# A change to a kernel

A Trainium2 kernel in raw Bass. Each change is traced through the code before it is run; then its result is given, and at the end why.

## The inputs

From the reference program:

~~~python
kernel_name = 'mk_decoder_preln_d1_seqx_r4_4040d3'
~~~

The reference program's inputs, by name, type and shape:

~~~text
x: float32 [16, 128, 256]
ctx_1024: float32 [16, 128, 256]
L0_attn_w_q: float32 [256, 256]
L0_attn_w_k: float32 [256, 256]
L0_attn_w_v: float32 [256, 256]
L0_xattn_Wq: float32 [8, 128, 256]
L0_xattn_bq: float32 [8, 128]
L0_xattn_Wk: float32 [8, 128, 256]
L0_xattn_bk: float32 [8, 128]
L0_xattn_Wv: float32 [8, 128, 256]
L0_xattn_bv: float32 [8, 128]
L0_xattn_Wc: float32 [256, 1024]
L0_xattn_bc: float32 [256]
L0_ffn_rw1: float32 [256, 256]
L0_ffn_rb1: float32 [256]
L0_ffn_rw2: float32 [256, 8]
L0_ffn_rb2: float32 [8]
L0_ffn_ew1: float32 [8, 256, 512]
L0_ffn_eb1: float32 [8, 512]
L0_ffn_ew2: float32 [8, 512, 256]
L0_ffn_eb2: float32 [8, 256]
~~~

## The kernel

This version passes the check below. Parts that the changes do not touch are left out, as marked.

~~~python
from contextlib import ExitStack
import numpy as np
import concourse.bass as bass
from concourse import mybir
F32 = mybir.dt.float32
F16 = mybir.dt.float16
BF16 = mybir.dt.bfloat16
U32 = mybir.dt.uint32
I32 = mybir.dt.int32
ALU = mybir.AluOpType
ACT = mybir.ActivationFunctionType
AX = mybir.AxisListType.X
P = 128
B, L, D = 16, 128, 256
GB = 4
G = B // GB
# ... lines 17 to 21 left out
E, HID = 8, 512
MC = HID // P
# ... lines 24 to 27 left out
DOWN = 1.0 / (UP * UP)
MID = 16.0
MID_DOWN = 1.0 / (MID * UP)
ATTN_SCALE = DOWN * DOWN / float(D) ** 0.5
ROW = 2 * D + 2 * E
def bc(ap, shape):
    return ap.to_broadcast(shape)
class Room:
    def __init__(self, ap):
        self.ap, self.at = ap, 0
    def take(self, a, b):
        view = self.ap[:, self.at:self.at + a * b].rearrange("p (a b) -> p a b", a=a)
        self.at += a * b
        assert self.at <= self.ap.shape[1]
        return view
    def cells(self, n, dt=F32):
        words = -(-n * (2 if dt is F16 else 4) // 4)
        view = self.ap[:, self.at:self.at + words]
        self.at += words
        assert self.at <= self.ap.shape[1]
        return view if dt is F32 else view.bitcast(dt)
    def grid(self, a, b, dt=F32):
        return self.cells(a * b, dt).rearrange("p (a b) -> p a b", a=a)
SLOTS = 3
STEPS = 6
LAG = 3
# ... lines 54 to 59 stand in the diff
FULL = -(-(OLD * L * 2 - E * (P - 1)) // P)
REST = (B * L * 2 - FULL * P + E * (P - 1)) // P
assert FULL + REST == TILES
WORDS_FULL = -(-FULL // STEPS)
WORDS = WORDS_FULL - (-REST // STEPS)
JO, JN = 2 * OLD, 2 * GB
FAR = 16384
SKIP = 8192
RW = ROW // 2
CONSTS = (("before", P), ("iota_p", P), ("iota_t", TILES), ("steps", B), ("less", E * E), ("token", B), ("iota8", E),
          ("ident", P), ("octal", STEPS))
def column(t):
    return t if t < FULL else t - FULL + WORDS_FULL * STEPS
def decoder(nc, a, out):
# ... lines 74 to 78 left out
    picked = nc.dram_tensor("picked", [2 * B * L, D], F32, kind="Internal").ap()
    base = nc.dram_tensor("resid", [B * L, D], F32, kind="Internal").ap()
    split = nc.dram_tensor("split", [P, PARTS, MC, 2, D], F16, kind="Internal").ap()
    with ExitStack() as ctx:
        def sb(name, shape, dt=F32):
            return ctx.enter_context(nc.sbuf_tensor(name, shape, dt))
# ... lines 85 to 88 left out
        eidx, dc, identh = sb("eidx", [P, B, 2]), sb("dc", [P, sum(n for _, n in CONSTS)]), sb("identh", [P, P], F16)
        up_f, up, down = (sb("up_f", [P, E, KC * HID]), sb("up", [P, E, MC, 2, D], F16), sb("down", [P, E, MC, 2, D], F16))
        row = sb("row", [P, GB, ROW], F16)
        ge, gs, g1, g2 = (sb(n, [P, GB]) for n in ("ge", "gs", "g1", "g2"))
        m1, m2 = sb("m1", [P, GB, E]), sb("m2", [P, GB, E])
        room, cols = Room(dc), {}
        for name, n in CONSTS:
            cols[name] = room.cells(n)
        before, iota_p, iota_t, steps, less, token, iota8, ident, octal = (cols[k] for k, _ in CONSTS)
        room = Room(up_f[:].rearrange("p e n -> p (e n)").bitcast(F16))
        w2h, w2l = room.take(KC, 3072), room.take(KC, 3072)
        w1h, w1l = room.take(KC, 768), room.take(KC, 768)
        r1h, r1l = sb("r1h", [P, KC, D], F16), sb("r1l", [P, KC, D], F16)
        wch, wcl = sb("wch", [P, H, D], F16), sb("wcl", [P, H, D], F16)
        rw2s = sb("rw2s", [P, KC, E])
        rb1s, rb1half = sb("rb1s", [P, KC]), sb("rb1half", [P, KC])
        rb2s = sb("rb2s", [P, E])
        bias = sb("bias", [P, 3 * H])
        bcs = sb("bcs", [P, D])
        cst = sb("cst", [P, 2 * P + 5 * P])
        cosT = cst[:, 0:P]
        sinT = cst[:, P:2 * P]
        masks = sb("masks", [P, 5, P], BF16)
        identb = sb("identb", [P, P], BF16)
        still = sb("still", [P, TOK], F16)
        nhalf = sb("nhalf", [P, GB])
        room = Room(up[:, 0:E // 2].rearrange("p e m k d -> p (e m k d)").bitcast(F32))
        cg = room.take(KC, TOK)
        qr, kr, v1 = room.take(KC, TOK), room.take(KC, TOK), room.take(GB, D)
        xn = sb("xn", [P, GB, D])
        room = Room(up[:, E // 2:E].rearrange("p e m k d -> p (e m k d)"))
        xTh, xTl, cTh, cTl = (room.take(KC, TOK) for _ in range(4))
        nh, nl = (room.take(GB, D) for _ in range(2))
        stats, mv = sb("stats", [P, GB, 6]), sb("mv", [P, GB, 2])
        veps, rstd, rstd_up = sb("veps", [P, GB]), sb("rstd", [P, GB]), sb("rstd_up", [P, GB])
        rope = sb("rope", [P, 4, TOK])
        small = sb("small", [P, 2 * GB * P + GB * D])
        room = Room(small)
        p1, pT1, xg = room.take(GB, P), room.take(GB, P), room.take(GB, D)
        mx1, nm1, sum1, inv1 = (sb(n, [P, GB]) for n in ("mx1", "nm1", "sum1", "inv1"))
        room = Room(down[:].rearrange("p e m k d -> p (e m k d)").bitcast(F32))
        kT, qT = room.take(H, TOK), room.take(H, TOK)
        v2 = sb("v2", [P, GB, H * DH])
        p2, pn2, pT2 = (sb(n, [P, 2, 4, P]) for n in ("p2", "pn2", "pT2"))
        nm2, sum2, inv2 = (sb(n, [P, 2, 4]) for n in ("nm2", "sum2", "inv2"))
        outs = sb("outs", [P, B * D])
        room = Room(outs)
        oTh, oTl = (room.cells(2 * H * P, F16).rearrange("p (s h t) -> p s h t", s=2, h=H) for _ in range(2))
        x1, x2 = room.take(GB, D), room.take(GB, D)
        rTh, rTl = sb("rTh", [P, KC, TOK], F16), sb("rTl", [P, KC, TOK], F16)
        xb, th = rope[:, 0:2, :], rope[:, 2:4, :]
        lg, mx8 = sb("lg", [P, GB, E]), sb("mx8", [P, GB, E])
        ix8 = sb("ix8", [P, GB, E], U32)
        gd = sb("gd", [P, GB])
        ixf = sb("ixf", [P, GB, 2])
        raws, halved = sb("raws", [P, 2 * MC * D]), sb("halved", [P, 2 * MC * 2 * D], F16)
        raw = [raws[:, k * MC * D:(k + 1) * MC * D].rearrange("p (m d) -> p m d", m=MC) for k in range(2)]
        halves = [halved[:, k * MC * 2 * D:(k + 1) * MC * 2 * D].rearrange("p (m k d) -> p m k d", m=MC, k=2)
# ... lines 147 to 155 left out
        tpA, tpB, pj0, pj1, sc0, sc1, ov, op = (
            bank(n) for n in ("tpA", "tpB", "pj0", "pj1", "sc0", "sc1", "ov", "op"))
# ... lines 158 to 194 left out
        row_out, base_out, up_hi, up_lo = (sem(n) for n in ("row_out", "base_out", "up_hi", "up_lo"))
        up_in, split_up_in, split_in = sem("up_in"), sem("split_up_in"), sem("split_in")
        spare_in, spare_hi, spare_lo = [sem(f"spare_in{q}") for q in range(3)], sem("spare_hi"), sem("spare_lo")
        room = Room(small)
        hot_old, hot_new = room.cells(2 * OLD * E), room.cells(2 * GB * E)
        both = room.grid(B, E, F16)
        over, mixed = room.grid(E, B), room.grid(E, E)
        place_old, place_new, rest = room.grid(OLD, E), room.grid(GB, E), room.grid(OLD, E)
        later = room.grid(OLD, E)
        slot, sloti, ti, ri = room.cells(JO + JN), room.cells(JO + JN, I32), room.cells(JO + JN, I32), room.cells(JO + JN, I32)
        tf, rf = room.cells(JO + JN, F16), room.cells(JO + JN)
        sign, signed = room.cells(B), room.cells(JO + JN)
        inv, mag, size, isneg, iszero, dsum = (room.cells(REST) for _ in range(6))
        texp, digits = room.cells(WORDS * STEPS), room.grid(WORDS, STEPS)
        packed = room.cells(WORDS)
        below = room.grid(REST, E)
# ... lines 211 to 218 stand in the diff
        pick = room.cells(E * P, F16)
        hot_t = room.cells((JO + JN) * REST)
        placed = room.cells(2 * B * E)
        room = Room(cst)
        got = [room.cells(RW, U32) for _ in range(SLOTS)]
        room = Room(up_f[:, E // 2:E].rearrange("p e n -> p (e n)"))
        hT = [room.grid(MC, P) for _ in range(BANKS)]
        hTh = [room.grid(MC, P, F16) for _ in range(SLOTS)]
        hTl = [room.grid(MC, P, F16) for _ in range(SLOTS)]
        xt = [room.grid(4, P, F16) for _ in range(SLOTS)]
        room = Room(wch[:].rearrange("p h d -> p (h d)").bitcast(F32))
        ys = [room.cells(D) for _ in range(SLOTS)]
        resid = v2[:].rearrange("p b n -> p (b n)").rearrange("p (b d) -> p b d", b=B)
        z0 = up_f[:, 0:E // 2].rearrange("p e n -> p (e n)").rearrange("p (b d) -> p b d", b=B)
        z1 = outs[:].rearrange("p (b d) -> p b d", b=B)
        beforeh, onesh, iotah = (sb(n, [P, P], F16) for n in ("beforeh", "onesh", "iotah"))
        gate = [sb(f"gate{s}", [P, 1]) for s in range(GATES)]
# ... lines 236 to 242 stand in the diff
        RANK_NEW, TABLE_NEW = USE + 8, USE + 9
        small_in, b2_hi, b2_lo, b2_lo_in = (sem(n) for n in ("small_in", "b2_hi", "b2_lo", "b2_lo_in"))
        chain, counted, hot_t_done, pay_done, lanes_done = (
            sem(n) for n in ("chain", "counted", "hot_t_done", "pay_done", "lanes_done"))
        idx_done, dst_done, texp_done, packed_done = (sem(n) for n in ("idx_done", "dst_done", "texp_done", "packed_done"))
        gathered = [sem(f"gathered{s}") for s in range(SLOTS)]
        scattered = [sem(f"scattered{s}") for s in range(SLOTS)]
        tp_full, tp_free, gated = sem("tp_full"), sem("tp_free"), sem("gated")
        h_full, h_kept, ht_full, silu_done, h_hi, h_lo = (
            sem(n) for n in ("h_full", "h_kept", "ht_full", "silu_done", "h_hi", "h_lo"))
        y_full, y_free, y_part = sem("y_full"), sem("y_free"), sem("y_part")
        z0_in, z1_in = ([sem(f"z{k}_in{g}") for g in range(G)] for k in range(2))
        early_done, out_done = sem("early_done"), sem("out_done")
        summed, fin_done, resid_in = sem("summed"), sem("fin_done"), sem("resid_in")
        picked_t = picked.rearrange("(k g p b) d -> k g p b d", k=2, b=GB, g=G)
        out_t = out.rearrange("b p d -> (b p) d").rearrange("(g p b) d -> g p b d", b=GB, g=G)
        block = ctx.enter_context(nc.Block())
        @block.sync
        def _(sp):
# ... lines 262 to 279 left out
            sp.sem_inc(base_out, 16)
# ... lines 281 to 301 left out
            for r in range(G - 1):
# ... lines 303 to 308 left out
                sp.dma_start(base_t[r], x2[:]).then_inc(base_out, 16)
# ... lines 310 to 338 left out
            sp.dma_start(base_t[G - 1], x2[:]).then_inc(base_out, 16)
            sp.wait_ge(base_out, 16 * G + 16)
            sp.dma_start(resid.rearrange("p (g b) d -> p g b d", b=GB),
                         base.rearrange("(g p b) d -> p g b d", b=GB, g=G)).then_inc(resid_in, 16)
            sp.wait_ge(early_done, 1)
            def scattered_for(k):
                n = sp.value_load(early_i[0:1, k:k + 1], min_val=16, max_val=16 * (TILES // SLOTS))
                for s in range(SLOTS):
                    sp.wait_ge(scattered[s], n)
            scattered_for(0)
            for g in range(G):
                sp.dma_start(z0[:, g * GB:(g + 1) * GB], picked_t[0, g]).then_inc(z0_in[g], 16)
# ... lines 351 to 360 stand in the diff
            pool.memset(nhalf[:], -0.5).then_inc(nhalf_set, 1)
            pool.memset(euler[:], 2.718281828459045).then_inc(nhalf_set, 1)
            pool.wait_ge(nhalf_set, 2)
            def power(k, n, bs=slice(0, GB)):
                pool.wait_ge(ln[k]["var"], n + 1)
                pool.tensor_tensor(rstd[:, bs], veps[:, bs], nhalf[:, bs], ALU.pow).then_inc(ln[k]["pow"], 1)
            def front(g, r=None):
                for i, dst in enumerate((qr, kr)):
                    pool.wait_ge(pj_free[0], PJ * g + i + 1)
                    pool.wait_ge(pj_free[1], PJ * g + i + 1)
                    if r is not None:
                        pool.wait_ge(max1, g)
                    pool.tensor_tensor(dst[:, 0, :], rope[:, 0, :], rope[:, 2, :], ALU.add)
                    pool.tensor_tensor(dst[:, 1, :], rope[:, 3, :], rope[:, 1, :], ALU.subtract)\
                        .then_inc(rope_add, 1)
                    if i == 0 and r is not None:
                        power(3, r)
                power(2, g)
                if r is None:
                    pool.wait_ge(bc_done, 1)
                pool.wait_ge(ln[2]["xn"], g + 1)
                pool.tensor_tensor(x1[:], x1[:], bcs[:].unsqueeze(1).to_broadcast([P, GB, D]), ALU.add)\
                    .then_inc(x1_bias, 1)
            def back(g, more):
                for n in range(8):
# ... lines 386 to 391 left out
                    for k in (slice(0, 2), slice(2, 4)):
                        pool.tensor_tensor(pn2[:, n % 2, k], p2[:, n % 2, k],
                                           inv2[:, n % 2, k].unsqueeze(2).to_broadcast([P, 2, P]), ALU.mult)\
# ... lines 395 to 402 left out
            def gather(t):
                s = t % SLOTS
                if t >= SLOTS:
                    pool.wait_ge(tp_free, t - SLOTS + 1)
                    pool.wait_ge(gated, t - SLOTS + 1)
                known = B if t >= FULL else OLD
                pool.indirect_dma_start(got[s], None, rows[0:known * L],
                                        bass.IndirectOffsetOnAxis(src_row[:, t:t + 1], 0),
                                        bounds_check=known * L - 1, oob_is_err=False).then_inc(gathered[s], 16)
            def scatter(t):
                s = t % SLOTS
                if t == 0:
                    pool.wait_ge(dst_done, 1)
                if t == FULL:
                    pool.wait_ge(dst_done, 2)
                pool.wait_ge(y_free, t + 2)
                pool.indirect_dma_start(picked, bass.IndirectOffsetOnAxis(dst_row[:, t:t + 1], 0), ys[s], None,
                                        bounds_check=2 * B * L - 1, oob_is_err=False).then_inc(scattered[s], 16)
# ... lines 421 to 427 left out
            for t in range(SLOTS, TILES):
                if t == FULL:
                    pool.wait_ge(row_out, 16 * G + 16)
                    pool.wait_ge(idx_done, 2)
                gather(t)
                if t >= TRAIL:
                    scatter(t - TRAIL)
                if t == CHOOSE + 5:
                    pool.wait_ge(gdiff, G)
                    pool.tensor_tensor(ge[:], euler[:], gd[:], ALU.pow).then_inc(gexp, 1)
                if t == NEW_LANES + 5:
                    pool.wait_ge(hot_t_done, 1)
# ... lines 440 to 446 stand in the diff
            copy = lambda out, in_, scale=1.0: act.activation(out, in_, ACT.Copy, scale=scale)
            def high(k, n, dst, bs=slice(0, GB)):
                act.wait_ge(ln[k]["xn"], n + 1)
                copy(dst, xn[:, bs]).then_inc(ln[k]["hi"], 1)
            def early(g, part):
                if part == 0:
                    act.wait_ge(cg_in, 16 * (g + 1))
                    copy(cTh[:], cg[:], UP).then_inc(c_hi, 1)
# ... lines 455 to 457 left out
            def turned(g):
                act.wait_ge(tpA_full, TPA * g + 1)
                copy(xTh[:], tpA[:].bitcast(F16)).then_inc(tpA_free, 1)
            def project(g, kind, js):
                for j in js:
# ... lines 463 to 466 left out
                    if kind == 1:
                        h0 = 512 * (j % 2)
                        copy(v2[:, j // 2, h0:h0 + 512], pj[s][:], DOWN).then_inc(pj_free[s], 1)
                    else:
                        out, b = ((kT, H + j), None, (qT, j))[kind]
                        act.activation(out[:, j, :], pj[s][:], ACT.Identity, bias=bias[:, b:b + 1],
                                       scale=DOWN).then_inc(pj_free[s], 1)
# ... lines 474 to 476 left out
            def router(r, u0, u1):
                for m in range(KC):
                    act.wait_ge(sc_full[m], (u0, u1)[m] + 2)
                    act.activation(th[:, m, :], sc[m][:], ACT.Tanh, bias=rb1half[:, m:m + 1],
                                   scale=0.5 * DOWN).then_inc(r_tanh, 1)
# ... lines 482 to 484 left out
            def part_high(r, k):
# ... lines 486 to 488 left out
                copy(halves[c][:, :, 0, :], raw[c][:], UP).then_inc(part_hi, 1)
            def weights_high(i, q, src):
                act.wait_ge(q, 16)
                copy(w2h[:, :, 1024 * i:1024 * i + 1024], src, UP).then_inc(w2_hi, 1)
            def front(g, r=None, final=False):
                if r is not None:
                    part_high(r, 1)
                for i, (bank_, full, free, use) in enumerate(((ov, ov_full, ov_free, OV * g), (op, op_full, op_free, OP * g))):
                    act.wait_ge(full, use + 1)
                    copy(v1[:, 2 * i:2 * i + 2, :], bank_[:], DOWN).then_inc(free, 1)
                if r is None:
                    weights_high(1, wv_in, wvf)
                project(g, 0, range(2))
                if r is not None:
# ... lines 503 to 505 left out
                if r is None:
                    weights_high(2, wq_in, wqf)
                act.wait_ge(neg1, g + 1)
                for b in range(GB):
                    last = act.activation(p1[:, b, :], sc0[:, b * P:(b + 1) * P], ACT.Exp,
                                          bias=nm1[:, b:b + 1], scale=ATTN_SCALE, accum_out=sum1[:, b:b + 1])
# ... lines 512 to 514 left out
                copy(pT1[:], tpA[:]).then_inc(tpA_free, 1)
                if r is not None:
                    act.wait_ge(sc_full[0], SC[0] * r + 7)
                    copy(rTh[:], sc0[:].bitcast(F16)).then_inc(sc_free[0], 1)
                project(g, 1, range(1))
                if r is not None:
# ... lines 521 to 525 left out
                if r is not None:
                    act.wait_ge(rope_add, 2 * g + 2)
                    router(r, SC[0] * r + 6, SC[1] * r + 4)
                else:
                    act.wait_ge(r_in, 64)
                    copy(r1h[:], r1f, UP).then_inc(r1_hi, 1)
                    copy(rb1half[:], rb1s[:], 0.5).then_inc(r1_hi, 1)
                    project(g, 1, range(4, 6))
                high(2, g, nh[:])
                project(g, 1, range(4 if r is not None else 6, 8))
                act.wait_ge(tpA_full, TPA * g + 3)
                copy(xTh[:], tpA[:].bitcast(F16)).then_inc(tpA_free, 1)
                if final:
                    spare_high(1)
                if r is None:
                    act.wait_ge(wc_in, 16)
                    copy(wch[:], wcf, UP).then_inc(wc_hi, 1)
                project(g, 2, range(1))
                if r is not None:
                    gate_exp(r)
            def up_high():
                act.wait_ge(up_in, 16)
                copy(up[:, E // 2, :, 0, :], up_f[:, 0, :].rearrange("p (m d) -> p m d", m=MC), UP).then_inc(up_hi, 1)
            def spare_high(q):
# ... lines 550 to 554 left out
                copy(up[:, SPARE[q], :, 0, :], spare[q].rearrange("p (m d) -> p m d", m=MC), UP).then_inc(spare_hi, 1)
            def back(g, more):
# ... lines 557 to 560 left out
                for n in range(8 + 4):
                    if n >= 4:
# ... lines 563 to 567 left out
                        copy(oTh[:, (m // 2) % 2, hh:hh + 4, :].rearrange("p a b -> p (a b)"), pj[m % 2][:], MID)\
# ... lines 569 to 578 left out
                    if not more and n == 10:
                        act.wait_ge(small_in, 48)
                        copy(b2, b2f, UP).then_inc(b2_hi, 1)
# ... lines 582 to 587 left out
                    for i in range(4):
                        last = act.activation(p2[:, s, i, :], sc[s][:, i * P:(i + 1) * P], ACT.Exp,
                                              bias=nm2[:, s, i:i + 1], scale=1.0,
# ... lines 591 to 595 left out
            copy(w1h, w1f, UP).then_inc(w1_hi, 1)
            high(1, 0, nh[:])
            act.wait_ge(cg_in, 16)
            copy(cTh[:], cg[:], UP).then_inc(c_hi, 1)
# ... lines 600 to 611 left out
            def last_turned(h):
                act.wait_ge(tpA_full, TPA * G + h + 1)
                t = slice(h * 2 * P, (h + 1) * 2 * P)
                copy(rTh[:, :, t], tpA[:].bitcast(F16).rearrange("p (c t) -> p c t", c=KC)[:, :, t]).then_inc(tpA_free, 1)
            def last_hidden(h):
                act.wait_ge(ov_full, HIDDEN[h] + KC - 1)
                for m in range(KC):
                    t = slice(h * 2 * P, (h + 1) * 2 * P)
                    act.activation(th[:, m, t], ov[:, m * 2 * P:(m + 1) * 2 * P], ACT.Tanh, bias=rb1half[:, m:m + 1],
                                   scale=0.5 * DOWN).then_inc(last_tanh, 1)
            def take(t):
                act.wait_ge(tp_full, t + 1)
                copy(xt[t % SLOTS][:].rearrange("p a b -> p (a b)"), tp[:].bitcast(F16)[:, 0:4 * P]).then_inc(tp_free, 1)
            def silu(t):
                k = t % BANKS
                if t >= BANKS:
                    act.wait_ge(h_lo, t - BANKS + 1)
                if t in (0, FULL):
                    act.wait_ge(texp_done, (0, FULL).index(t) + 1)
                e = act.value_load(texp_i[0:1, bass.ds(column(t), 1)], min_val=0, max_val=E - 1)
                act.wait_ge(ht_full, t + 1)
                for m in range(MC):
# ... lines 634 to 650 stand in the diff
                if t + 2 < TILES:
                    take(t + 2)
                if t == 0:
                    last_hidden(0)
                if t == 1:
# ... lines 656 to 667 stand in the diff
                for b in range(bs.start, bs.stop):
                    last = dve.bn_stats(stats[:, b, :], src[:, b, :])
                last.then_inc(ln[k]["stats"], 1)
                dve.wait_ge(ln[k]["stats"], n + 1)
                dve.sem_inc(waited, 1)
                for b in range(bs.start, bs.stop):
                    last = dve.bn_aggr(mv[:, b, :], stats[:, b, :])
                last.then_inc(ln[k]["aggr"], 1)
                dve.wait_ge(ln[k]["aggr"], n + 1)
                dve.tensor_scalar(veps[:, bs], mv[:, bs, 1], EPS, None, ALU.add).then_inc(ln[k]["var"], 1)
            def normed(k, n, src, bs=slice(0, GB)):
# ... lines 679 to 681 left out
                for b in range(bs.start, bs.stop):
                    last = dve.tensor_scalar(xn[:, b, :], src[:, b, :], mv[:, b, 0:1], rstd_up[:, b:b + 1],
                                             ALU.subtract, ALU.mult)
                last.then_inc(ln[k]["xn"], 1)
            def low(k, n, hi, dst, bs=slice(0, GB)):
                dve.wait_ge(ln[k]["xn"], n + 1)
                dve.wait_ge(ln[k]["hi"], n + 1)
                dve.tensor_tensor(dst, xn[:, bs], hi, ALU.subtract).then_inc(ln[k]["lo"], 1)
            def context_low(g):
                dve.wait_ge(c_hi, g + 1)
                dve.scalar_tensor_tensor(out=cTl[:], in0=cg[:], scalar=UP, in1=cTh[:], op0=ALU.mult,
                                         op1=ALU.subtract).then_inc(c_lo, 1)
# ... lines 694 to 707 left out
            def weights_low2(i, src):
                dve.wait_ge(w2_hi, i + 1)
                dve.scalar_tensor_tensor(out=w2l[:, :, 1024 * i:1024 * i + 1024], in0=src, scalar=UP,
                                         in1=w2h[:, :, 1024 * i:1024 * i + 1024], op0=ALU.mult,
                                         op1=ALU.subtract).then_inc(w2_lo, 1)
            def part_low(r, k):
                dve.wait_ge(part_hi, 4 * r + k + 1)
                dve.scalar_tensor_tensor(out=halves[k % 2][:, :, 1, :], in0=raw[k % 2][:], scalar=UP,
                                         in1=halves[k % 2][:, :, 0, :], op0=ALU.mult, op1=ALU.subtract).then_inc(part_lo, 1)
            def weights_low():
                dve.wait_ge(up_hi, 1)
                dve.scalar_tensor_tensor(out=up[:, E // 2, :, 1, :], in0=up_f[:, 0, :].rearrange("p (m d) -> p m d", m=MC),
                                         scalar=UP, in1=up[:, E // 2, :, 0, :], op0=ALU.mult,
                                         op1=ALU.subtract).then_inc(up_lo, 1)
            def spare_low(q):
                dve.wait_ge(spare_hi, q + 1)
                dve.scalar_tensor_tensor(out=up[:, SPARE[q], :, 1, :], in0=spare[q].rearrange("p (m d) -> p m d", m=MC),
                                         scalar=UP, in1=up[:, SPARE[q], :, 0, :], op0=ALU.mult,
                                         op1=ALU.subtract).then_inc(spare_lo, 1)
# ... lines 727 to 765 left out
            def choose(r, bank_, full, free, use):
                dve.wait_ge(full, use + 1)
                dve.scalar_tensor_tensor(out=lg[:], in0=bank_[:, 0:GB * E].rearrange("p (b e) -> p b e", b=GB),
                                         scalar=0.5, in1=rb2s[:].unsqueeze(1).to_broadcast([P, GB, E]),
# ... lines 770 to 780 left out
                dve.tensor_tensor(gd[:], mx8[:, :, 1], mx8[:, :, 0], ALU.subtract).then_inc(gdiff, 1)
                iob = iota8.unsqueeze(1).to_broadcast([P, GB, E])
# ... lines 783 to 785 left out
                dve.tensor_copy(eidx[:, bass.ds(r * GB, GB), :], ixf[:]).then_inc(kept, 1)
                dve.tensor_tensor(m1[:], iob, ixf[:, :, 0:1].to_broadcast([P, GB, E]), ALU.is_equal)
                dve.tensor_tensor(m2[:], iob, ixf[:, :, 1:2].to_broadcast([P, GB, E]), ALU.is_equal).then_inc(hot, 1)
# ... lines 789 to 803 left out
            def front(g, r=None, final=False):
# ... lines 805 to 864 left out
                if r is None:
                    dve.wait_ge(r1_hi, 1)
                    dve.scalar_tensor_tensor(out=r1l[:], in0=r1f, scalar=UP, in1=r1h[:], op0=ALU.mult,
                                             op1=ALU.subtract).then_inc(r1_lo, 1)
# ... lines 869 to 872 left out
                    dve.scalar_tensor_tensor(out=wcl[:], in0=wcf, scalar=UP, in1=wch[:], op0=ALU.mult,
                                             op1=ALU.subtract).then_inc(wc_lo, 1)
# ... lines 875 to 905 left out
            def slots_of(hot_k, place, first_j, n):
                at = 2 * E * (first_j // 2)
# ... lines 908 to 931 left out
            def lane_rows(j0, j1):
                dve.tensor_tensor(hot_r[:, j0:j1, :], iotah[:].unsqueeze(1).to_broadcast([P, j1 - j0, P]),
                                  rf[:, j0:j1].unsqueeze(2).to_broadcast([P, j1 - j0, P]), ALU.is_equal).then_inc(lanes_done, 1)
# ... lines 935 to 939 left out
            def old_counts():
# ... lines 941 to 943 left out
                done(dve.scalar_tensor_tensor(out=over[:, :, 0:OLD], in0=count.unsqueeze(2).to_broadcast([P, E, OLD]),
                                              scalar=-float(P - 1), in1=steps[:, 0:OLD].unsqueeze(1).to_broadcast([P, E, OLD]),
# ... lines 946 to 948 left out
            def old_tiles():
# ... lines 950 to 952 left out
                done(dve.tensor_scalar(quota, full_first, -1.0, float(FULL), ALU.mult, ALU.add))
                settled()
                done(dve.scalar_tensor_tensor(out=used, in0=quota, scalar=0.0, in1=full_n, op0=ALU.max, op1=ALU.min))
                dve.tensor_scalar(first_s, full_first, float(P), None, ALU.mult)
                settled()
                done(dve.tensor_scalar(used_s, used, float(P), None, ALU.mult))
            def old_places():
# ... lines 960 to 962 left out
                dve.tensor_tensor(ends_old[:, 1:G - 1], ranks[:, GB:OLD:GB, E - 1],
                                  used_s[:, E - 1:E].to_broadcast([P, G - 2]), ALU.max)
                dve.tensor_copy(ends_old[:, 0:1], used_s[:, E - 1:E])
                done(dve.tensor_tensor(place_old, ranks, over_experts(first_s, OLD), ALU.add))
                settled()
                dve.scalar_tensor_tensor(out=rest, in0=later, scalar=-float(FAR), in1=ranks, op0=ALU.mult, op1=ALU.add)\
                    .then_inc(ov_free, 1)
                done(dve.scalar_tensor_tensor(out=place_old, in0=later, scalar=float(FAR), in1=place_old, op0=ALU.mult,
# ... lines 971 to 975 left out
                dve.tensor_tensor(open_, count, used_s, ALU.subtract)
                dve.tensor_scalar(rest_n, count, -float(FAR), None, ALU.add)
                done(dve.tensor_scalar(off_o, used_s, -1.0, float(FULL * P + FAR), ALU.mult, ALU.add))
            def old_lanes():
# ... lines 980 to 988 left out
                hot_v = hot_t[:, 0:JO * FULL].rearrange("p (j t) -> p j t", j=JO)
                settled()
                done(dve.tensor_tensor(hot_v, iotah[:, 0:FULL].unsqueeze(1).to_broadcast([P, JO, FULL]),
                                       tf[:, c].unsqueeze(2).to_broadcast([P, JO, FULL]), ALU.is_equal))
                settled()
                dve.tensor_tensor(pay[:, 0:JO * FULL].rearrange("p (j t) -> p j t", j=JO), hot_v,
                                  signed[:, c].unsqueeze(2).to_broadcast([P, JO, FULL]), ALU.mult).then_inc(pay_done, 1)
            def sources(use, n, at):
# ... lines 997 to 1002 left out
                dve.tensor_scalar(src_row[:, at:at + n], mag[:, 0:n], -1.0, 0.0, ALU.add, ALU.max).then_inc(idx_done, 1)
            def targets(n, at):
                dve.tensor_scalar(size[:, 0:n], mag[:, 0:n], -1.0, None, ALU.add)
                dve.tensor_scalar(isneg[:, 0:n], inv[:, 0:n], 0.0, float(B * L), ALU.is_lt, ALU.mult)
                done(dve.tensor_scalar(iszero[:, 0:n], inv[:, 0:n], 0.0, float(SKIP), ALU.is_equal, ALU.mult))
# ... lines 1008 to 1010 left out
                dve.tensor_tensor(dst_row[:, at:at + n], dsum[:, 0:n], iszero[:, 0:n], ALU.add).then_inc(dst_done, 1)
            def new_counts():
# ... lines 1013 to 1015 left out
                done(dve.tensor_tensor(over, left.unsqueeze(2).to_broadcast([P, E, B]),
                                       steps.unsqueeze(1).to_broadcast([P, E, B]), ALU.is_gt))
                settled()
                done(dve.tensor_reduce(left_n, over, AX, ALU.add))
            def new_tiles():
# ... lines 1021 to 1023 left out
                done(dve.scalar_tensor_tensor(out=shift_o, in0=rest_first, scalar=float(P), in1=off_o, op0=ALU.mult, op1=ALU.add))
# ... lines 1025 to 1035 left out
            def new_lanes():
# ... lines 1037 to 1039 left out
                settled()
                dve.tensor_scalar(ti, sloti, 7, None, ALU.arith_shift_right)
                done(dve.tensor_scalar(ri[:, c], sloti[:, c], P - 1, None, ALU.bitwise_and))
                settled()
                dve.tensor_copy(tf, ti)
                done(dve.tensor_copy(rf[:, c], ri[:, c]))
                settled()
                dve.tensor_tensor(hot_t.rearrange("p (j t) -> p j t", t=REST),
                                  iotah[:, FULL:TILES].unsqueeze(1).to_broadcast([P, JO + JN, REST]),
# ... lines 1049 to 1059 stand in the diff
                settled()
                dve.tensor_scalar(early_i[:], sooner_n, 16.0, 16.0, ALU.mult, ALU.max).then_inc(early_done, 1)
            def hidden_low(t):
                s = t % SLOTS
                dve.wait_ge(h_hi, t + 1)
                dve.scalar_tensor_tensor(out=hTl[s][:], in0=hT[t % BANKS][:], scalar=MID, in1=hTh[s][:], op0=ALU.mult,
                                         op1=ALU.subtract).then_inc(h_lo, 1)
            def keep_hidden(t):
                dve.wait_ge(h_full, t + 1)
                dve.tensor_copy(pre[t % BANKS], hb[t % BANKS][:]).then_inc(h_kept, 1)
            def take(t):
                s = t % SLOTS
                if t in (0, FULL):
                    dve.wait_ge(texp_done, (0, FULL).index(t) + 1)
                e = dve.value_load(texp_i[0:1, bass.ds(column(t), 1)], min_val=0, max_val=E - 1)
                dve.wait_ge(gathered[s], 16 * (t // SLOTS + 1))
                if t >= GATES:
                    dve.wait_ge(y_free, t - GATES + 2)
                dve.tensor_scalar(gate[t % GATES][:], got[s].bitcast(F32)[:, bass.ds(e + D, 1)], MID_DOWN, None,
                                  ALU.mult).then_inc(gated, 1)
            def weigh_out(t):
                s = t % SLOTS
                if t >= SLOTS:
                    dve.wait_ge(scattered[s], 16 * (t // SLOTS))
                dve.wait_ge(y_full, t + 1)
                g, y = gate[t % GATES], yb[t % BANKS]
                dve.tensor_scalar(ys[s], y[:, 0:D], g[:], None, ALU.mult).then_inc(y_part, 1)
                dve.wait_ge(y_part, t + 1)
                dve.scalar_tensor_tensor(out=ys[s], in0=y[:, D:2 * D], scalar=g[:], in1=ys[s],
                                         op0=ALU.mult, op1=ALU.add).then_inc(y_free, 1)
            def back(g, more):
# ... lines 1091 to 1102 left out
                def outputs_low(m):
                    hh = 4 * (m % 2)
                    dve.wait_ge(o_hi, 8 * g + m + 1)
                    dve.scalar_tensor_tensor(out=oTl[:, (m // 2) % 2, hh:hh + 4, :].rearrange("p a b -> p (a b)"),
                                             in0=pj[m % 2][:], scalar=MID,
                                             in1=oTh[:, (m // 2) % 2, hh:hh + 4, :].rearrange("p a b -> p (a b)"),
                                             op0=ALU.mult, op1=ALU.subtract).then_inc(pj_free[m % 2], 1)
# ... lines 1110 to 1117 left out
                def residual(b, src):
                    if b == 0:
                        dve.wait_ge(x1_bias, g + 1)
                        dve.wait_ge(base_out, 16 * g + 16)
# ... lines 1122 to 1169 left out
                if not more:
# ... lines 1171 to 1173 left out
                    sources(TABLE_OLD, FULL, 0)
# ... lines 1175 to 1178 left out
                    tile_experts(full_first, full_n, FULL, 0)
# ... lines 1180 to 1188 left out
                    targets(FULL, 0)
                    dve.wait_ge(b2_hi, 1)
                    dve.scalar_tensor_tensor(out=b2l[0:E, :], in0=b2f[0:E, :], scalar=UP, in1=b2[0:E, :], op0=ALU.mult,
                                             op1=ALU.subtract).then_inc(b2_lo, 1)
# ... lines 1193 to 1199 left out
            dve.scalar_tensor_tensor(out=w1l[:], in0=w1f, scalar=UP, in1=w1h[:], op0=ALU.mult,
                                     op1=ALU.subtract).then_inc(w1_lo, 1)
# ... lines 1202 to 1208 left out
                back(g, True)
                front(g + 1, g)
            back(G - 2, True)
            front(G - 1, G - 2, final=True)
            back(G - 1, False)
            norm(3, G, x2, HALVES[1])
            dve.sem_inc(y_free, 1)
            last_turned(0)
# ... lines 1217 to 1232 stand in the diff
                if t == 1:
                    last_turned(1)
                if t == 2:
                    last_hidden(1)
                if t == CHOOSE:
                    choose(G - 1, ov, ov_full, ov_free, LOGITS - 1)
                if t == CHOOSE + 1:
                    ones_and_signs(slice(OLD, B), hot_new, JO, G)
# ... lines 1241 to 1253 left out
                if t == NEW_LANES + 3:
                    sources(TABLE_NEW, REST, FULL)
                if t == NEW_LANES + 4:
                    pack(WORDS_FULL, WORDS)
                    targets(REST, FULL)
# ... lines 1259 to 1265 left out
            for g in range(G):
                b = slice(g * GB, (g + 1) * GB)
                dve.wait_ge(z0_in[g], 16)
                dve.tensor_tensor(z0[:, b], z0[:, b], resid[:, b, :], ALU.add).then_inc(summed, 1)
            for g in range(G):
                b = slice(g * GB, (g + 1) * GB)
                dve.wait_ge(summed, g + 1)
                dve.wait_ge(z1_in[g], 16)
                dve.tensor_tensor(z0[:, b], z0[:, b], z1[:, b], ALU.add).then_inc(fin_done, 1)
        @block.tensor
        def _(pe):
            def transposes(bankA, bankB, hi, lo, fullA, fullB, lows, n):
                for dst, src, full in ((bankA, hi, fullA), (bankB, lo, fullB)):
                    if full is fullB:
# ... lines 1280 to 1337 left out
            def front(g, r=None):
                pe.wait_ge(tpA_free, TPA * g + 1)
                pe.wait_ge(tpB_free, TPB * g + 1)
                for i in range(4):
                    if r is not None or i >= 2:
# ... lines 1343 to 1365 left out
                pe.matmul(sc0[:], identb[:], masks[:, 0:1, :].to_broadcast([P, 4, P]), start=True, stop=True,
                          skip_group_check=True)
# ... lines 1368 to 1407 left out
            def ranks(bs, use_counted, free):
# ... lines 1409 to 1411 left out
                pe.matmul(ov[:, 0:n_all * E], beforeh[:], both[:, bs].rearrange("p b e -> p (b e)"), start=True, stop=True,
                          skip_group_check=True)
                for b in range(n_all):
                    n = n_all - b
                    ins = pe.matmul(ov[:, (b + 1) * E:(n_all + 1) * E].rearrange("p (n e) -> p n e", n=n), onesh[:],
                                    both[:, bs.start + b:bs.start + b + 1, :].to_broadcast([P, n, E]), start=False, stop=True,
                                    skip_group_check=True)
# ... lines 1419 to 1427 left out
            def turn(t):
                s = t % SLOTS
                pe.wait_ge(gathered[s], 16 * (t // SLOTS + 1))
# ... lines 1431 to 1436 left out
            def back(g, more):
# ... lines 1438 to 1467 left out
                for n in range(8 + 4):
# ... lines 1469 to 1493 left out
                    if n in (6, 8, 10, 11):
# ... lines 1495 to 1505 left out
                        for h in range(H):
# ... lines 1507 to 1509 left out
                            if not more and (b, h) == (1, H // 2 - 1):
                                table(JO, FULL, 1, JO // 8, RANK_OLD)
                        last.then_inc(op_full, 1)
            def keep_warm(bank_, count):
                for _ in range(count):
                    pe.matmul(bank_[:], still[:, 0:P], still[:], start=True, stop=True, skip_group_check=True)
# ... lines 1516 to 1529 left out
            def last_rows(h):
# ... lines 1531 to 1533 left out
                for dst, at, full in ((tpA, 0, tpA_full), (tpB, D, tpB_full)):
                    if at == D:
                        pe.wait_ge(ln[3]["lo"], G + h)
                    view = dst[:].bitcast(F16)
                    for c in range(KC):
                        for b in range(HALVES[h].start, HALVES[h].stop):
                            last = pe.transpose(view[:, c * TOK + b * P:c * TOK + (b + 1) * P],
                                                row[:, b, at + c * P:at + (c + 1) * P], identh[:])
# ... lines 1542 to 1560 left out
            down_rows = down[:].rearrange("p e m k d -> p (e m k d)")
# ... lines 1562 to 1568 left out
            def first_layer(t, e):
                b = hb[t % BANKS]
                if t < 1 or t == TILES - 1:
                    pe.wait_ge(tp_free, t + 1)
                for c in range(KC):
                    for i, (w, x) in enumerate(((0, c), (0, KC + c), (1, c))):
                        ins = pe.matmul(b[:], xt[t % SLOTS][:, x, :], up_chunks[:, bass.ds(e * MC + 2 * c, 2), w, :],
                                        start=(c == 0 and i == 0), stop=(c == KC - 1 and i == 2))
                ins.then_inc(h_full, 1)
            def turn_hidden(t):
                k = t % BANKS
                pe.wait_ge(h_kept, t + 1)
                for m in range(MC):
                    ins = pe.transpose(ht[k][:, m * P:(m + 1) * P], pre[k][:, m * P:(m + 1) * P], ident)
                ins.then_inc(ht_full, 1)
# ... lines 1584 to 1590 stand in the diff
                    pe.matmul(y[:, 0:D], hTl[q][:, m, :], down_rows[:, bass.ds(at, D)],
                              start=False, stop=False, skip_group_check=True)
                pe.matmul(y[:, 0:D], pick[:, bass.ds(e * P, P)], b2, start=False, stop=True,
                          skip_group_check=True).then_inc(y_full, 1)
            pe.wait_ge(sc_free[0], SC[0] * (G - 1) + 5)
            turn(0)
            turn(1)
            pe.wait_ge(packed_done, 1)
# ... lines 1599 to 1602 left out
            pe.wait_ge(spare_lo, 3)
            pe.wait_ge(split_up_in, 16)
            for t in range(TILES + LAG):
                k = column(t) % STEPS
                if k == 0 and 0 < t < TILES:
                    before, own = own, experts()
                if t < TILES:
                    first_layer(t, own[k])
# ... lines 1611 to 1616 stand in the diff
                if t >= LAG:
# ... lines 1618 to 1625 stand in the diff
                    load(column(t) // STEPS + 1)
                if t + 2 < TILES:
                    turn(t + 2)
                if t == 0:
                    last_hidden(0)
                if t == 1:
                    last_rows(1)
                if t == 2:
# ... lines 1634 to 1640 left out
def extra_data(np, n, data):
# ... lines 1642 to 1645 left out
    down_w = n["L0_ffn_ew2"].reshape(E, MC, P, D).transpose(2, 0, 1, 3).reshape(P, E, MC * D)
    data["staged"] = np.concatenate([down_w, up_w[:, 0:E // 2]], axis=1).reshape(P, PARTS, MC, D)
    data["late"] = up_w[:, E // 2:E]
    data["eb1"] = n["L0_ffn_eb1"].reshape(E, MC, P).transpose(2, 0, 1).reshape(P, E * MC)
# ... lines 1650 to 1652 left out
    data["disp"] = np.concatenate([
        (p[:, None] < p[None, :]).astype(f), row(p), row(np.arange(TILES)), row(P * np.arange(B)),
        row((np.arange(E)[None, :] < np.arange(E)[:, None]).reshape(-1)),
        (P * np.arange(B)[None, :] + p[:, None] + 1).astype(f), row(np.arange(E)), np.eye(P, dtype=f),
        row(float(E) ** np.arange(STEPS))], axis=1)
# ... lines 1658 to 1704 left out
~~~

## The check

Each version is built for the chip and then run in the instruction-level simulator with its race detector on. The run must end, and the outputs must be finite and agree with the reference within bounds. A version can fail by a data race, a semaphore race, a deadlock, NaN or inf, wrong values, a read of memory that it has not written, or a refusal by the build. The simulator fills memory that was never written with NaN and refuses most reads of bytes that still belong to an earlier tile.

## Change 1, to the kernel above

~~~diff
--- before.py
+++ after.py
@@ -54,6 +54,8 @@
 TILES = (B * L * 2 + E * (P - 1)) // P
 TRAIL = 2 * LAG + 2
 GATES = 8
+TAIL = 4
+BODY = TILES - TAIL
 BANKS = 2
 OLD = B - GB
 CHOOSE, NEW_COUNTS, NEW_LANES = 3, 6, 8
@@ -211,8 +213,8 @@
         pay = room.cells((JO + JN) * REST, F16)
         (count, full_n, full_first, quota, used, used_s, first_s, open_, off_o, off_n, rest_n, rest_first, last_t, shift_o,
          shift_n, left, left_n) = (room.cells(E) for _ in range(17))
-        sooner, sooner_n = room.grid(G, TILES // SLOTS), room.cells(G)
-        ends, ends_old = room.cells(G), room.cells(G - 1)
+        sooner, sooner_n = room.grid(G + 1, TILES // SLOTS), room.cells(G + 1)
+        ends, ends_old = room.cells(G + 1), room.cells(G - 1)
         hot_r = raws[:].bitcast(F16).rearrange("p (j n) -> p j n", n=P)
         room = Room(halved[:].bitcast(F32))
         b1, b2f, b2, b2l = room.cells(E * MC), room.cells(D), room.cells(D, F16), room.cells(D, F16)
@@ -236,7 +238,7 @@
         pre = [p2[:, k].rearrange("p a b -> p (a b)") for k in range(BANKS)]
         src_row, dst_row = sb("src_row", [P, TILES], U32), sb("dst_row", [P, TILES], U32)
         texp_i, packed_i = sb("texp_i", [P, WORDS * STEPS], I32), sb("packed_i", [P, WORDS], I32)
-        early_i, euler = sb("early_i", [P, G], I32), sb("euler", [P, GB])
+        early_i, euler = sb("early_i", [P, G + 1], I32), sb("euler", [P, GB])
         tp, hb, ht, yb = sc0, (pj0, pj1), (op, sc1), (tpA, tpB)
         USE = OV * G
         RANK_OLD, TABLE_OLD, HIDDEN, LOGITS = USE + 1, USE + 2, (USE + 3, USE + 5), USE + 7
@@ -351,10 +353,15 @@
             for g in range(G - 1):
                 scattered_for(g + 1)
                 sp.dma_start(z1[:, g * GB:(g + 1) * GB], picked_t[1, g]).then_inc(z1_in[g], 16)
-            for g in range(G - 1):
+            scattered_for(G)
+            sp.wait_ge(base_out, 16 * G + 16)
+            sp.dma_start(z1[:, (G - 1) * GB:], picked_t[1, G - 1]).then_inc(z1_in[G - 1], 16)
+            for g in range(G):
                 sp.wait_ge(fin_done, g + 1)
                 sp.dma_start(out_t[g], z0[:, g * GB:(g + 1) * GB]).then_inc(out_done, 16)
             sp.wait_ge(out_done, 16 * G)
+            for s in range(SLOTS):
+                sp.wait_ge(scattered[s], 16 * (TILES // SLOTS))
         @block.gpsimd
         def _(pool):
             pool.memset(still[:], 0.0).then_inc(still_set, 1)
@@ -440,7 +447,14 @@
                     pool.tensor_tensor(pay.rearrange("p (j t) -> p j t", j=JO + JN),
                                        hot_t.rearrange("p (j t) -> p j t", j=JO + JN),
                                        signed.unsqueeze(2).to_broadcast([P, JO + JN, REST]), ALU.mult).then_inc(pay_done, 1)
+            def hidden_low(t):
+                if t == BODY:
+                    pool.wait_ge(h_lo, BODY)
+                pool.wait_ge(h_hi, t + 1)
+                pool.tensor_tensor(hTl[t % SLOTS][:], hT[t % BANKS][:], hTh[t % SLOTS][:], ALU.subtract).then_inc(h_lo, 1)
             for t in range(TILES - TRAIL, TILES):
+                if t >= TILES - TRAIL + 2 and t - 2 + TAIL < TILES:
+                    hidden_low(t - 2 + TAIL)
                 scatter(t)
         @block.scalar
         def _(act):
@@ -634,17 +648,39 @@
                     last = act.activation(hT[k][:, m, :], ht[k][:, m * P:(m + 1) * P], ACT.Silu,
                                           bias=b1[:, bass.ds(e * MC + m, 1)], scale=DOWN)
                 last.then_inc(silu_done, 1)
-                act.wait_ge(silu_done, t + 1)
+                n = t + 1 + max(t - BODY, 0)
+                act.wait_ge(silu_done, n)
                 if t >= SLOTS:
                     act.wait_ge(y_full, t - SLOTS + 1)
-                act.activation(hTh[t % SLOTS][:], hT[k][:], ACT.Copy, scale=MID).then_inc(h_hi, 1)
+                if t < BODY:
+                    act.activation(hTh[t % SLOTS][:], hT[k][:], ACT.Copy, scale=MID).then_inc(h_hi, 1)
+                else:
+                    copy(hT[k][:], hT[k][:], MID).then_inc(silu_done, 1)
+                    act.wait_ge(silu_done, n + 1)
+                    copy(hTh[t % SLOTS][:], hT[k][:]).then_inc(h_hi, 1)
             act.wait_ge(row_out, 16 * (G - 1) + 16)
             last_high(0)
             take(0)
             take(1)
             last_turned(0)
-            for t in range(TILES + 1):
-                if t > 0:
+            def keep_hidden(t):
+                if t == BODY:
+                    act.wait_ge(h_kept, BODY)
+                act.wait_ge(h_full, t + 1)
+                copy(pre[t % BANKS], hb[t % BANKS][:]).then_inc(h_kept, 1)
+            def weigh_out(t):
+                if t == BODY:
+                    act.wait_ge(gated, TILES)
+                    act.wait_ge(y_free, BODY + 1)
+                act.wait_ge(scattered[t % SLOTS], 16 * (t // SLOTS))
+                act.wait_ge(y_full, t + 1)
+                copy(ys[t % SLOTS], yb[t % BANKS][:, 0:D], gate[t % GATES][:]).then_inc(y_free, 1)
+            for t in range(TILES + LAG + 1):
+                if t - LAG - 1 >= BODY:
+                    weigh_out(t - LAG - 1)
+                if BODY <= t < TILES:
+                    keep_hidden(t)
+                if 0 < t <= TILES:
                     silu(t - 1)
                 if t == 0:
                     last_high(1)
@@ -656,12 +692,6 @@
                     last_turned(1)
                 if t == 2:
                     last_hidden(1)
-            act.wait_ge(base_out, 16 * G + 16)
-            for s in range(SLOTS):
-                act.wait_ge(scattered[s], 16 * (TILES // SLOTS))
-            act.dma_start(z1[:, (G - 1) * GB:], picked_t[1, G - 1]).then_inc(z1_in[G - 1], 16)
-            act.wait_ge(fin_done, G)
-            act.dma_start(out_t[G - 1], z0[:, (G - 1) * GB:]).then_inc(out_done, 16)
         @block.vector
         def _(dve):
             def norm(k, n, src, bs=slice(0, GB)):
@@ -1049,11 +1079,12 @@
                                   tf.unsqueeze(2).to_broadcast([P, JO + JN, REST]), ALU.is_equal).then_inc(hot_t_done, 1)
             def counts_of_ends():
                 dve.tensor_copy(ends[:, G - 1:G], place_new[:, 0, E - 1:E])
+                dve.tensor_scalar(ends[:, G:G + 1], last_t[:, E - 1:E], float(P), float(FULL * P), ALU.mult, ALU.add)
                 done(dve.tensor_scalar(ends[:, 0:G - 1], ends_old, shift_o[:, E - 1:E], -float(FAR), ALU.add, ALU.add))
                 settled()
                 done(dve.scalar_tensor_tensor(out=sooner, in0=iota_t.rearrange("p (n s) -> p n s", s=SLOTS)[:, :, 0].unsqueeze(1)
-                                              .to_broadcast([P, G, TILES // SLOTS]), scalar=float(P),
-                                              in1=ends.unsqueeze(2).to_broadcast([P, G, TILES // SLOTS]),
+                                              .to_broadcast([P, G + 1, TILES // SLOTS]), scalar=float(P),
+                                              in1=ends.unsqueeze(2).to_broadcast([P, G + 1, TILES // SLOTS]),
                                               op0=ALU.mult, op1=ALU.is_lt))
                 settled()
                 done(dve.tensor_reduce(sooner_n, sooner, AX, ALU.add))
@@ -1217,16 +1248,16 @@
             take(0)
             take(1)
             normed(3, G, x2, HALVES[1])
-            for t in range(TILES + LAG + 1):
+            for t in range(BODY + LAG + 1):
                 if t >= LAG + 1:
                     weigh_out(t - LAG - 1)
                 if t + 2 < TILES:
                     take(t + 2)
                 if t == 0:
                     rows_low_half(1)
-                if 2 <= t < TILES + 2:
+                if 2 <= t < BODY + 2:
                     hidden_low(t - 2)
-                if t < TILES:
+                if t < BODY:
                     keep_hidden(t)
                 if t == 0:
                     last_hidden(0)
@@ -1584,7 +1615,14 @@
             def second_layer(t, e):
                 q, y = t % SLOTS, yb[t % BANKS]
                 pe.wait_ge(h_lo, t + 1)
-                for m in range(MC):
+                if t >= BODY:
+                    pe.wait_ge(y_free, t)
+                for m in range(MC) if t >= BODY else ():
+                    at = e * (2 * MC * D) + m * 2 * D
+                    for h, w in ((hTh, 0), (hTh, D), (hTl, 0)):
+                        pe.matmul(y[:, 0:D], h[q][:, m, :], down_rows[:, bass.ds(at + w, D)],
+                                  start=(m == 0 and h is hTh and w == 0), stop=False, skip_group_check=True)
+                for m in range(MC) if t < BODY else ():
                     at = e * (2 * MC * D) + m * 2 * D
                     pe.matmul(y[:], hTh[q][:, m, :], down_rows[:, bass.ds(at, 2 * D)],
                               start=(m == 0), stop=False, skip_group_check=True)
@@ -1611,6 +1649,8 @@
                 if t == 1:
                     pe.wait_ge(op_free, OP * G)
                     pe.wait_ge(sc_free[1], SC[1] * (G - 1) + 4)
+                if 1 <= t <= TILES:
+                    turn_hidden(t - 1)
                 if t == LAG:
                     pe.wait_ge(split_in, 64)
                     pe.wait_ge(b2_lo_in, 16)
@@ -1618,8 +1658,6 @@
                     old = column(t - LAG) % STEPS
                     same = t >= TILES or column(t) // STEPS == column(t - LAG) // STEPS
                     second_layer(t - LAG, (own if same else before)[old])
-                if 1 <= t <= TILES:
-                    turn_hidden(t - 1)
                 if k == LOAD_AT and column(t) // STEPS + 1 < WORDS and t < TILES:
                     if column(t) // STEPS + 1 == WORDS_FULL:
                         pe.wait_ge(packed_done, 2)
~~~

### Trace

1. The hunks in order.
- Constants: TAIL=4, BODY=TILES-4.
- `sooner`, `sooner_n`, `ends` and `early_i` grow from G to G+1.
- sync: takes over the last `z1` load and the last store, adds `scattered_for(G)` and a closing wait on all `scattered`.
- gpsimd: `hidden_low` for tail tiles (`hTl`, `h_lo`).
- scalar: `silu` scales `hT` in place for the tail; new `keep_hidden` (`pre`, `h_kept`) and `weigh_out` (`ys`, `y_free`); longer loop; its DMAs removed.
- vector: `ends[G]` added, loop cut to BODY.
- tensor: a tail form of `second_layer`, with `turn_hidden` moved ahead of it.

2. Numbers. TILES=(4096+1016)//128=39, BODY=35, FULL=17, REST=22, WORDS=7, JO=24, JN=8, TRAIL=8. Tail tiles are 35 to 38. TILES//SLOTS=13.

3. Space in `small` (2048 words). 192+64+64+128+64=512. The places and rests add 320, giving 832. Four of 32 give 960; `tf`, `rf` 1008; `sign`, `signed` 1056; six of 22 give 1188; digits 1272; `packed` 1279; `below` 1455; `pay` 352 gives 1807; seventeen of 8 give 1943. New: 65+5+5+3=78, so 2021. It fits. `iota_t` is 39=13*3, and the broadcasts agree on [P,5,13].

4. Vector trips. `range(39)`: `weigh_out(t-4)` reaches 34, `hidden_low(t-2)` with t<37 reaches 34, `keep_hidden` reaches 34, `take` reaches 38. Scalar: `keep_hidden` 35..38, `weigh_out` at t=39..42 does 35..38, `silu` still 0..38. Pool: `hidden_low(t+2)` at t=33..36 does 35..38. Every tile is handled once.

5. Are shared semaphores handed over with an order? `h_lo`: `pool.wait_ge(h_lo, BODY)`, after 35 vector increments. `h_kept`: `act.wait_ge(h_kept, BODY)`. `y_free`: one initial increment plus 35 makes 36, and `act.wait_ge(y_free, BODY + 1)` waits for 36. `silu_done` has one owner: t=35 gives 36 then 37 (n=36); t=36 gives 38 (n=37+1=38) then 39. The counts match, so no wait is met by a foreign increment.

6. Does moving `turn_hidden(t-1)` before `second_layer(t-3)` lose the guard on `ht[(t-1)%2]`, still read by `silu(t-3)`? `h_lo` at t-2 used to stand in front. Now `pe.wait_ge(h_kept, t)` does. On vector, `keep_hidden(t-1)` follows `hidden_low(t-3)`, whose `dve.wait_ge(h_hi, t-2)` comes after scalar's wait on `silu_done`. At t=3: `keep_hidden(2)` follows `hidden_low(0)`. In the tail, scalar runs `silu(t-3)`, with its `silu_done` wait, one trip before `keep_hidden(t-1)`. The bank is free on both paths.
`op` at t=1 is covered by `pe.wait_ge(op_free, OP * G)`, which stays in front of the new place.

7. `pre` and `hb` in the tail. `keep_hidden(35)` overwrites the `pre` of tile 33; `silu(33)` ran on trip 34 and waited `ht_full` 34, so PE had finished. `first_layer(37)` overwrites the `hb` of 35; PE passed `h_kept` 36 in `turn_hidden(35)` on trip 36. Ordered.

8. `yb` banks. Body tiles were protected because `hidden_low(t)` came after `weigh_out(t-2)` on vector. The tail loses that, and adds `pe.wait_ge(y_free, t)`: `weigh_out(t-2)` makes `y_free` equal t. t=35 needs 35 (tile 33), t=37 needs 37 (tile 35, scalar). Exact, so there is no collision of PE write and reader.

9. `ys` and `gate`. `weigh_out(35)` waits `scattered[2]` at 176 = 11 scatters, the last being tile 32; `weigh_out(36)` waits 192, tile 33; `weigh_out(38)` waits 192, tile 35. `scatter(t)` waits `y_free` t+2, which scalar's copy supplies. Gates 35..38 occupy cells 3..6; the last `take` is 38, and `act.wait_ge(gated, TILES)` covers all the writes. A per-partition scale is legal: the Trainium skill (ScalarE: Activation LUTs) allows scale as an immediate or a [128,1] operand.

10. Tail `hT`, `hTh`, `hTl`. The in-place copy waits `silu_done` n, and the fp16 copy waits n+1, so both same-engine reads are guarded. `silu(37)` waits `h_lo` 36, that is Pool's read of `hT` for tile 35. `hTl[t%3]`: `h_hi` follows `act.wait_ge(y_full, t-2)`, so PE has left the slot. Operands are in SBUF and so legal for GpSimd. The value is MID*silu minus its fp16 part, as in the body.

11. Tail `second_layer`: hi*hi, hi*lo, lo*hi into `y[:, 0:D]`, with start only at m=0 first; then the bias matmul. The body's two halves are summed on vector; the tail accumulates the same terms in one half, and scalar reads only that half. No unwritten column is read.

12. Deadlock, walked. Scalar 36: `keep_hidden(36)`, `silu(35)`. PE 38: `second_layer(35)` needs `h_lo` 36, Pool after `scatter(32)`, `y_free` 34, vector `weigh_out(32)`, `y_full` 33: done on PE 35. Scalar 39: `weigh_out(35)` needs `y_full` 36 (PE 38), then `silu(38)` needs `ht_full` 39 (PE 39, before `second_layer(36)`). `second_layer(36)` needs `h_lo` 37, Pool after `scatter(33)`: vector. `hidden_low(38)` comes after `scatter(35)`, `y_free` 37, scalar 39; then `h_hi` 39 from the same scalar trip. PE 41 needs `h_lo` 39 and `y_free` 38 (scalar 40). No cycle. With the old PE order `silu(38)` would sit behind `second_layer(36)`, still satisfiable.

13. sync. `scattered_for(G)` reads `early_i[4]`, written with the other four before `early_done`. Does `ends[G]` name the end of all used tiles? `shift_o` uses `rest_first*P` with FULL*P in `off_o`, so rest units are relative to FULL, matching `last_t*P + FULL*P` if `last_t` is an exclusive cumulative end. Its definition is left out (`tile_experts`); the printed lines do not contradict it. For an end of T tiles, the count of n with 3n<T is ceil(T/3), which covers tile T-1, and at most 13 fits `max_val`. Later tiles would hold only skipped rows.

14. `z1[:, 12:16]` lies over `x2` (words 3072 to 4096). Its DMA reader is closed by `base_out` 16*G+16, and its vector readers precede `base_done` G+1, for which sync waits before that last store. `fin_done` for g=3 still follows `z1_in[3]`, now issued by sync before the stores, so no circular wait. `out_done` totals 16*G.

15. Forecast: no fault follows from the printed lines. The riskiest new access is PE's earlier write of `ht`, closed by `h_kept` together with the order `hidden_low` before `keep_hidden`. The residual risk is the unseen meaning of `last_t`; an undercount there would give an early read of `picked`.

Verdict before the run: it passes the check (chance of passing: 80 in 100).

### Result

The version passed the check.

## Why change 1 passed

A near version failed with a data race:

~~~text
PsumBankConflict: PSUM bank conflict (core 0): PE WRITE(tpB) and the earlier DVE READ(tpB) both use PSUM bank 1, partitions 0-31, and nothing orders them: the earlier instruction is DVE instruction #835 and engine PE is only synchronized with DVE instructions through #833.
[cut]
~~~

From that version to this one:

~~~diff
--- before.py
+++ after.py
@@ -1616,5 +1616,5 @@
                 q, y = t % SLOTS, yb[t % BANKS]
                 pe.wait_ge(h_lo, t + 1)
-                if t >= BODY + BANKS:
+                if t >= BODY:
                     pe.wait_ge(y_free, t)
                 for m in range(MC) if t >= BODY else ():
~~~

The easiest place to break was the reuse of the two `yb` banks at the hand-over, tiles 35 and 36.

In the body `second_layer(t)` waits `h_lo` t+1. That increment comes from the vector `hidden_low(t)`, which in its trip follows `weigh_out(t - 2)`, the last reader of that bank. So `h_lo` carried the bank's release with it.

For the tail `h_lo` comes from gpsimd. For tile 35, `pool.wait_ge(h_lo, BODY)` reaches only vector `hidden_low(34)`, and the preceding `scatter(32)` reaches only `weigh_out(32)`. `weigh_out(33)`, which reads `yb[1]` = `tpB`, comes one vector trip later. Under `if t >= BODY:`, `pe.wait_ge(y_free, t)` asks for 35 at tile 35. That is the one initial increment plus 34 calls, so `weigh_out(33)` is done.

The near version began that wait at `BODY + BANKS` = 37, leaving tiles 35 and 36 without it. Its message names PE WRITE(tpB) against DVE READ(tpB) #835, with PE synchronized only through #833. Likely this is tile 35's first matmul against `weigh_out(33)`, with #833 the last vector `hidden_low`; tile 36 on `tpA` was not run to a report.

The deciding rule is in the Trainium skill (PSUM) and the message: two engines on one bank and quadrant need an order.

On a chip. No chip run of this version is shown, and a pass in the simulator leaves that open.

The trace in hindsight. The forecast was right. Step 8 decided it: it saw that the tail loses the order through `hidden_low` and that `pe.wait_ge(y_free, t)` restores it, with 35 for tile 35 and 37 for tile 37. Step 15 ranked the earlier write of `ht` as riskiest, while the near version broke at the `yb` banks that step 8 had closed. Step 13 rested on the left-out definition of `last_t`; the pass settles that doubt for the tested inputs in the simulator only.

To carry over. When the last trips of a loop move a producer to another engine, check what its semaphore also ordered by that engine's program order, and see that the new wait starts at the first moved trip and not one bank rotation later.
